# A change to a kernel

A Trainium2 kernel in Tile for eight cores. Each change is traced through the code before it is run; then its result is given, and at the end why.

## The inputs

From the reference program:

~~~python
kernel_name = 'mk_flamingo_gated_d2_seqx_r4_bf2016'
~~~

The reference program's inputs, by name, type and shape, before any split over the cores:

~~~text
x: bfloat16 [16, 256, 256]
ctx_1024: bfloat16 [16, 77, 256]
mask_BxSxS2_ff0: bfloat16 [16, 256, 77]
g_xattn: bfloat16 [2]
g_ffn: bfloat16 [2]
L0_xattn_w_q: bfloat16 [256, 256]
L0_xattn_b_q: bfloat16 [256]
L0_xattn_w_kv: bfloat16 [256, 512]
L0_xattn_b_kv: bfloat16 [512]
L0_xattn_w_out: bfloat16 [256, 256]
L0_xattn_b_out: bfloat16 [256]
L0_ffn_w1: bfloat16 [8, 256, 1024]
L0_ffn_b1: bfloat16 [8, 1024]
L0_ffn_w2: bfloat16 [8, 1024, 256]
L0_ffn_b2: bfloat16 [8, 256]
L0_ffn_wr: bfloat16 [256, 8]
L0_ffn_br: bfloat16 [8]
L1_xattn_wq_kernel: bfloat16 [256, 256]
L1_xattn_wq_bias: bfloat16 [256]
L1_xattn_wk_kernel: bfloat16 [256, 256]
L1_xattn_wk_bias: bfloat16 [256]
L1_xattn_wv_kernel: bfloat16 [256, 256]
L1_xattn_wv_bias: bfloat16 [256]
L1_ffn_Wg: bfloat16 [256, 8]
L1_ffn_bg: bfloat16 [8]
L1_ffn_W1: bfloat16 [8, 256, 256]
L1_ffn_b1: bfloat16 [8, 256]
L1_ffn_W2: bfloat16 [8, 256, 256]
L1_ffn_b2: bfloat16 [8, 256]
~~~

## The kernel

This version passes the check below. Parts that the changes do not touch are left out, as marked.

~~~python
import numpy as np
import concourse.bass as bass
import concourse.tile as tile
from concourse import mybir
from concourse.libnrt import PhysicalAddress, get_dma_mask_from_physical, logical_to_physical_core_id
F32 = mybir.dt.float32
BF = mybir.dt.bfloat16
F16 = mybir.dt.float16
I32 = mybir.dt.int32
U32 = mybir.dt.uint32
AF = mybir.ActivationFunctionType
OP = mybir.AluOpType
AX = mybir.AxisListType
ET = mybir.EngineType
ALL = ("core_a", "core_b", "hbm")
Z = 77
LNEXP = "natural_log_exp_and_others"
E = 8
def input_shard_spec():
    return {
        "x": (ALL, None, None),
        "ctx_1024": (ALL, None, None),
        "mask_BxSxS2_ff0": (ALL, None, None),
    }
def _bf(a):
    import ml_dtypes
    return np.ascontiguousarray(a).astype(ml_dtypes.bfloat16)
def _consts():
    p = np.arange(128)
    ident = np.eye(128)
# ... lines 31 to 37 left out
    big = -1e12
# ... lines 39 to 41 left out
    sgn = np.tile(np.where(np.arange(8) < 4, 1.0, -1.0)[None, :], (128, 1))
    top = np.zeros((128, 8))
    top[0, 4:] = -255
    parts = (("ident", ident), ("orow", np.tile(onerow, (1, 2))), ("m_sz", m_sz), ("_", np.zeros((128, 1))), ("m_zs", m_zs), ("ones", ones), ("tri", tri), ("sgn", sgn), ("top", top))
# ... lines 46 to 56 left out
    cf = np.zeros((128, 16), np.float32)
# ... lines 58 to 61 left out
    return _bf(cb), off, _bf(kr), cf, np.tile(np.arange(512, dtype=np.float16)[None, :], (128, 1)), _bf(hmx)
def kernel(tc, ins, outs, dbg=None):
# ... lines 64 to 71 left out
    with tc.sbuf_pool(name="cst", bufs=1) as cst, tc.sbuf_pool(name="wk", bufs=1) as wk, tc.psum_pool(name="ps", bufs=1) as ps:
        def big(shape=(128, 1024), dt=F32):
            return ps.tile(list(shape), dt, name="big", tag="big", bufs=2)
        def sm(shape=(128, 512), dt=F32):
            return ps.tile(list(shape), dt, name="sm", tag="sm", bufs=2)
        def acc(shape=(128, 512), dt=F32):
            return ps.tile(list(shape), dt, name="acc", tag="acc", bufs=2)
        RB1, RB2 = 0, 64
        rr = "(k p) f -> p k f"
        x = cst.tile([128, 4, 256], BF, name="x")
        nhalf = cst.tile([128, 2], F32, name="nhalf")
        eps = cst.tile([128, 1], F32, name="eps")
        rw = cst.tile([128, 4 * 288 + 3 * 256 + 16], BF, name="rw")
        wz = cst.tile([128, 128], BF, name="wz")
# ... lines 86 to 92 left out
        cb = cst.tile([128, cb_np.shape[1]], BF, name="cb")
        ctx = cst.tile([Z, 2, 256], BF, name="ctx")
# ... lines 95 to 97 left out
        wt = cst.tile([128, 2], F32, name="wt")
        wqp = [cst.tile([128, 2, 288], BF, name=f"wqp{i}") for i in range(2)]
        wkp = [cst.tile([128, 2, 288], BF, name=f"wkp{i}") for i in range(2)]
        wv = [cst.tile([128, 2, 256], BF, name=f"wv{i}") for i in range(2)]
        rows = cst.tile([128, 128], BF, name="rows")
# ... lines 103 to 109 left out
        nc.vector.memset(rw[:, 576:1936], 0.0)
        nc.vector.memset(rows[:], 0.0)
        nc.gpsimd.dma_start(out=wkp[0][:, :, 0:256], in_=ins["L0_xattn_w_kv"][:, 0:256].rearrange(rr, p=128))
        def brow(eng, ap, dst):
            eng.dma_start(out=dst[0:1, 0:256], in_=ap.unsqueeze(0))
        brow(nc.scalar, ins["L0_xattn_b_kv"][0:256], bqk[1])
        nc.scalar.dma_start(out=wqp[0][:, :, 0:256], in_=ins["L0_xattn_w_q"][:, :].rearrange(rr, p=128))
        nc.sync.dma_start(out=x[:, 2:4, :], in_=xv[:, 2:4, :])
        hmx = cst.tile([96, 6, 2 * Z], BF, name="hmx")
        nc.sync.dma_start(out=hmx[:], in_=d_hmx[:, :].rearrange("p (j z) -> p j z", j=6))
        nc.scalar.preload_act_table_set(LNEXP)
        brow(nc.sync, ins["L0_xattn_b_q"][:], bqk[0])
        nc.gpsimd.dma_start(out=wv[0][:], in_=ins["L0_xattn_w_kv"][:, 256:512].rearrange(rr, p=128))
        kbd = [cst.tile([112, 3, 6 if i == 0 else 3, 2, Z], BF, name=f"kbd{i}") for i in range(2)]
        nc.sync.dma_start(out=kbd[0][96:112], in_=d_kr[0])
        nc.sync.dma_start(out=cb[:, 384:], in_=d_cb[:, 384:])
        brow(nc.sync, ins["L0_xattn_b_kv"][256:512], bvb[0])
        msk = cst.tile([128, 4, Z], BF, name="msk")
        gg = cst.tile([128, 4], BF, name="gg")
        nc.sync.dma_start(out=gg[:, 0:2], in_=ins["g_xattn"][:].partition_broadcast(128))
        nc.sync.dma_start(out=gg[:, 2:4], in_=ins["g_ffn"][:].partition_broadcast(128))
        wout = cst.tile([128, 2, 256], BF, name="wout")
# ... lines 132 to 138 left out
        cf = cst.tile([128, 16], F32, name="cf")
        nc.sync.dma_start(out=cf[:], in_=d_cf[:, :])
        startup.__exit__(None, None, None)
        def c(name):
            o, w = cof[name]
            return cb[:, o:o + w]
        ident = c("ident")
        w1 = [cst.tile([128, 2, 1024], BF, name=f"w1_{e}", tag=f"wa{e}") for e in range(E)]
        w2 = [cst.tile([128, 8, 256], BF, name=f"w2_{e}") for e in range(E)]
        wrt = [cst.tile([128, 2, 8], BF, name=f"wrt{i}") for i in range(2)]
        io = cst.tile([128, 512], F16, name="io")
        v1 = cst.tile([128, E, 2, 256], BF, name="v1")
        v2 = cst.tile([128, E, 2, 256], BF, name="v2")
        bw = cst.tile([128, 2, 256], BF, name="bw")
        xs1 = [cst.tile([128, 2, 258], BF, name=f"xs1_{b}") for b in range(2)]
        oh1 = [cst.tile([128, 2, 258], BF, name=f"oh1_{b}") for b in range(2)]
        yE_all = cst.tile([128, 4, 2, 512], BF, name="yE")
        yE4 = [yE_all[:, e] for e in range(4)]
        yE = yE4 + yE4
        xE4 = [cst.tile([128, 2, 512], BF, name=f"xE{e}") for e in range(4)]
        xE = xE4 + xE4
        xs = cst.tile([128, 2, 1024], BF, name="xs")
        ys = cst.tile([128, 2, 1024], BF, name="ys")
        def late_loads():
            nc.sync.dma_start(out=rows[RB1:RB1 + 64, :], in_=ins["L0_ffn_b1"][:, :].rearrange("e (i c) -> (e i) c", c=128))
            nc.sync.dma_start(out=rows[RB2:RB2 + 16, :], in_=ins["L0_ffn_b2"][:, :].rearrange("e (i c) -> (e i) c", c=128))
            brow(nc.sync, ins["L1_xattn_wq_bias"][:], bqk[2])
            nc.sync.dma_start(out=wrt[0][:], in_=ins["L0_ffn_wr"][:, :].rearrange(rr, p=128))
            nc.sync.dma_start(out=brt[0][0:1, :], in_=ins["L0_ffn_br"][:].unsqueeze(0))
            nc.sync.dma_start(out=io[:], in_=d_io[:, :])
            nc.sync.dma_start(out=wqp[1][:, :, 0:256], in_=ins["L1_xattn_wq_kernel"][:, :].rearrange(rr, p=128))
            nc.sync.dma_start(out=kbd[1][96:112], in_=d_kr[1, :, :, 0:3])
            for e in range(E):
                nc.sync.dma_start(out=w1[e][:], in_=ins["L0_ffn_w1"][e].rearrange(rr, p=128))
                nc.sync.dma_start(out=w2[e][:], in_=ins["L0_ffn_w2"][e].rearrange(rr, p=128))
            nc.sync.dma_start(out=wrt[1][:], in_=ins["L1_ffn_Wg"][:, :].rearrange(rr, p=128))
            nc.sync.dma_start(out=brt[1][0:1, :], in_=ins["L1_ffn_bg"][:].unsqueeze(0))
            nc.sync.dma_start(out=bw[0:8, 1, :], in_=ins["L1_ffn_b2"][:, :])
            nc.sync.dma_start(out=v1[:], in_=ins["L1_ffn_W1"][:, :, :].rearrange("e (k p) f -> p e k f", p=128))
            nc.sync.dma_start(out=v2[:], in_=ins["L1_ffn_W2"][:, :, :].rearrange("e (k p) f -> p e k f", p=128))
        def late_fills(after):
            for buf, w in ((yE_all[:].rearrange("p e k n -> p (e k n)"), 4096), (xs[:, 0, 512:1024], 512), (xs[:, 1, 512:1024], 512), (bw[:, 0, :], 256)):
                n = w // 256
                v = buf.rearrange("p (n w) -> p n w", n=n)
                nc.gpsimd.tensor_copy(v[:, :, 0:1], after.unsqueeze(1).broadcast_to([128, n, 1]))
                for j in range(n):
                    nc.gpsimd.memset(v[:, j, :], 0.0)
            nc.sync.dma_start(out=bw[0:8, 0, :], in_=ins["L1_ffn_b1"][:, :])
            for b in range(2):
                nc.gpsimd.memset(xs1[b][:, :, 0:1], 0.0)
                nc.gpsimd.memset(xs1[b][:, :, 257:258], 0.0)
                nc.gpsimd.memset(oh1[b][:, 0, :], 0.0)
        tg = cst.tile([128, 4], F32, name="tg")
        nc.gpsimd.memset(kbd[1][0:96].rearrange("p g j b z -> p (g j b z)"), 0.0)
        bTb = cst.tile([128, 64], F32, name="bTb")
        def bias_cols2():
            pT = sm([128, 128])
            nc.tensor.matmul(pT[:, 0:96], lhsT=rows[:], rhs=ident[:, 0:96], start=True, stop=True)
            nc.vector.tensor_copy(bTb[:, 0:16], pT[:, 64:80])
            nc.vector.tensor_copy(bTb[:, 16:48].rearrange("p (a c) -> p a c", c=2), pT[:, 0:64].rearrange("p (a c) -> p a c", c=4)[:, :, 2:4])
        def warm(n, rhs, lhs=None, pool=None):
            pw = (pool or acc)()
            for _ in range(n):
                nc.tensor.matmul(pw[:, 0:rhs.shape[1]], lhsT=ident if lhs is None else lhs, rhs=rhs, start=True, stop=True, skip_group_check=True)
        def warm_table(fn, src):
            nc.scalar.activation(wt[0:src.shape[0], 0:1], src, fn)
        inv = float(1.0 / np.sqrt(32.0))
        ctxT = cst.tile([128, 2, 2, Z], BF, name="ctxT")
        warm(24, wz[:], wz[:])
        for b in range(2):
            p = sm([128, 2, 128], BF)
            for k in range(2):
                nc.tensor.transpose(p[:, k, 0:Z], ctx[:, b, k * 128:(k + 1) * 128], ident[0:Z, 0:Z])
            nc.scalar.activation(ctxT[:, :, b, :], p[:, :, 0:Z], AF.Identity)
        va = [cst.tile([Z, 2, 16 if i == 0 else 8, 17 if i == 0 else 33], BF, name=f"va{i}") for i in range(2)]
        def prep_k(i, pool, kts):
            d = 16 if i == 0 else 32
            hg = 96 // d
            for g in range(3):
                if i == 0 or g == 0:
                    pp = (sm if i == 0 and g == 2 else pool)()
                p = pp[:, 0:2 * Z] if i == 0 else pp[:, g * 2 * Z:(g + 1) * 2 * Z]
                for k in range(2):
                    nc.tensor.matmul(p[0:96, :], lhsT=wkp[i][:, k, g * 96:(g + 1) * 96], rhs=ctxT[:, k, :, :].rearrange("p b z -> p (b z)"), start=k == 0, stop=False)
                nc.tensor.matmul(p[0:96, :], lhsT=bqk[2 * i + 1][:, g * 96:(g + 1) * 96], rhs=c("orow")[:, 0:2 * Z], start=False, stop=True)
                nh = min(hg, 256 // d - g * hg)
                if i == 0:
                    kt = wk.tile([96, 2 * Z], BF, name="kt", bufs=3)
                    nc.scalar.activation(kt[:], p[0:96, :], AF.Identity)
                    kts.append((kt, nh))
                    yield
            if i == 1:
                for g in range(3):
                    for j in range(min(hg, 8 - g * hg)):
                        nc.scalar.activation(kbd[i][32 * j:32 * j + 32, g, j].rearrange("p b z -> p (b z)"), pp[32 * j:32 * j + 32, g * 2 * Z:(g + 1) * 2 * Z], AF.Identity)
                yield
        def split_k(eng, kts, g):
            kt, nh = kts[g]
            eng.tensor_tensor(
                out=kbd[0][0:96, g, 0:nh].rearrange("p j b z -> p j (b z)"),
                in0=kt[:].unsqueeze(1).broadcast_to([96, nh, 2 * Z]), in1=hmx[:, 0:nh, :], op=OP.mult)
        def prep_v(i, pool):
            d = 16 if i == 0 else 32
            nc.gpsimd.memset(va[i][:, :, :, d:d + 1], 1.0)
            p = pool()
            for b in range(2):
                o = p[0:Z, b * 256:(b + 1) * 256]
                for k in range(2):
                    nc.tensor.matmul(o, lhsT=ctxT[:, k, b, :], rhs=wv[i][:, k, :], start=k == 0, stop=False, skip_group_check=True)
                nc.tensor.matmul(o, lhsT=c("orow")[:, 0:Z], rhs=bvb[i], start=False, stop=True, skip_group_check=True)
            pv = p[0:Z, 0:512].rearrange("z (b h d) -> z b h d", b=2, d=d)
            if i == 0:
# ... lines 251 to 253 left out
        def ln_stats(xin, b, pool=False, order=(0, 1)):
            mv = wk.tile([128, 2, 2], F32, name="mv", bufs=3)
            sts = [wk.tile([128, 6], F32, name="st", bufs=4) for _ in range(2)]
            for t in order:
                nc.vector.bn_stats(sts[t][:], xin[:, 2 * b + t, :])
            for t in range(2):
                nc.vector.bn_aggr(mv[:, t, :], sts[t][:])
            rs = wk.tile([128, 2], F32, name="rs", bufs=3)
            ve = wk.tile([128, 2], F32, name="ve", bufs=3)
            if pool:
                nc.vector.tensor_scalar(ve[:].unsqueeze(2), mv[:, :, 1:2], 1e-5, None, OP.add)
                nc.gpsimd.tensor_tensor(rs[:], ve[:], nhalf[:], OP.pow)
            else:
                nc.scalar.activation(ve[:].unsqueeze(2), mv[:, :, 1:2], AF.Ln, bias=eps[:])
                nc.scalar.activation(rs[:], ve[:], AF.Exp, scale=-0.5)
            return mv, rs
        def ln_norm(xin, b, xn, o, mv, rs):
            for t in range(2):
                nc.vector.tensor_scalar(xn[:, o + t, :], xin[:, 2 * b + t, :], mv[:, t, 0:1], rs[:, t:t + 1], OP.subtract, OP.mult)
        def ln_out(xn, xnT, o, dve, pool=None):
            p = (pool or sm)([128, 2, 256], BF)
            for t in range(2):
                for k in range(2):
                    nc.tensor.transpose(p[:, k, t * 128:(t + 1) * 128], xn[:, o + t, k * 128:(k + 1) * 128], ident)
            if dve:
                nc.vector.tensor_copy(xnT[:, :, o * 128:o * 128 + 256], p[:])
            else:
                nc.scalar.activation(xnT[:, :, o * 128:o * 128 + 256], p[:], AF.Identity)
        lastp = {}
        def attention(i, xin, xout, b):
            H = 16 if i == 0 else 8
            d = 256 // H
            hg = 96 // d
            xn = wk.tile([128, 2, 256], BF, name="xa", bufs=2)
            xnT = wk.tile([128, 2, 256], BF, name="xaT", bufs=2)
            mv, rs = ln_stats(xin, b, i == 0)
            nm = wk.tile([128, 2, 112], BF, name="nm", bufs=2)
# ... lines 291 to 296 left out
            qa = wk.tile([112, 3, 256], BF, name="qa", bufs=2)
            swap = i == 1 and b == 1
            early = i == 1 and b == 0
            def query(g):
                p = acc() if (g < 2 if swap else g == 2) else sm()
                for k in range(2):
                    nc.tensor.matmul(p[0:96, 0:256], lhsT=wqp[i][:, k, g * 96:(g + 1) * 96], rhs=xnT[:, k, :], start=k == 0, stop=False)
                nc.tensor.matmul(p[0:96, 0:256], lhsT=bqk[2 * i][:, g * 96:(g + 1) * 96], rhs=c("orow"), start=False, stop=True)
                if (g == 2 if swap else early and g == 1):
                    nc.vector.tensor_scalar(qa[0:96, g, :], p[0:96, 0:256], inv, None, OP.mult)
                else:
                    nc.scalar.activation(qa[0:96, g, :], p[0:96, 0:256], AF.Identity, scale=1.0 if i == 0 else inv)
# ... lines 309 to 315 left out
            def scores(o, g, nh, tt):
                masked = i == 1 or tt == 0
                nc.tensor.matmul(o, lhsT=qa[0:96, g, tt * 128:(tt + 1) * 128], rhs=kbd[i][0:96, g, 0:nh, b, :], start=True, stop=not masked)
                if masked:
                    m = c("m_sz") if i == 0 else msk1[:, 2 * b + tt, :]
                    nc.tensor.matmul(o, lhsT=ident, rhs=m.unsqueeze(1).broadcast_to([128, nh, Z]), start=False, stop=True)
# ... lines 322 to 359 left out
            pt = wk.tile([Z, H, 256], BF, name="pt", tag="pt", bufs=2)
# ... lines 361 to 375 left out
            ao = wk.tile([128, 2, 256], BF, name="ao", bufs=2)
            pvs, rcs = [], {}
            def weigh(tt):
                p = acc()
                pv = p[:, 0:H * (d + 1)].rearrange("p (h e) -> p h e", e=d + 1)
                for h in range(H):
                    nc.tensor.matmul(pv[:, h, :], lhsT=pt[:, h, tt * 128:(tt + 1) * 128], rhs=va[i][:, b, h, :], start=True, stop=True, skip_group_check=True)
                pvs.append(pv)
            def scale(tt):
                pv, t = pvs[tt], 2 * b + tt
                if i == 0 or tt == 0:
                    for u in ((tt,) if i == 0 else (0, 1)):
                        rcs[u] = wk.tile([128, 16], F32, name="rc", bufs=4)
                        nc.vector.reciprocal(rcs[u][:, 0:H].unsqueeze(2), pvs[u][:, :, d:d + 1])
                rc = rcs[tt]
                if i == 0:
                    nc.vector.tensor_tensor(ao[:, tt, :].rearrange("p (h d) -> p h d", d=d), pv[:, :, 0:d], rc[:, 0:H].unsqueeze(2).broadcast_to([128, H, d]), OP.mult)
                else:
                    af = wk.tile([128, 256], F32, name="af", bufs=2)
                    nc.vector.tensor_tensor(af[:].rearrange("p (h d) -> p h d", d=d), pv[:, :, 0:d], rc[:, 0:H].unsqueeze(2).broadcast_to([128, H, d]), OP.mult)
                    (nc.vector if tt else nc.gpsimd).tensor_tensor(xout[:, t, :], af[:], xin[:, t, :], OP.add)
            weigh(0)
            yield "V0"
            if b == 0 and i == 0:
                scale(0)
                yield "W0"
# ... lines 402 to 408 left out
            if i == 0:
                pp = sm([128, 2, 2, 128], BF)
                for tt in range(2):
                    for k in range(2):
                        nc.tensor.transpose(pp[:, tt, k, :], ao[:, tt, k * 128:(k + 1) * 128], ident)
                aoT = wk.tile([128, 2, 2, 128], BF, name="aoT", bufs=2)
                nc.vector.tensor_copy(aoT[:], pp[:])
                po = sm([128, 2, 256])
                for tt in range(2):
                    nc.tensor.matmul(po[:, tt, :], lhsT=c("orow")[:, 0:128], rhs=bo, start=tt == 0, stop=False, skip_group_check=True)
                yield "P"
                for tt in range(2):
                    for k in range(2):
                        nc.tensor.matmul(po[:, tt, :], lhsT=aoT[:, tt, k, :], rhs=wout[:, k, :], start=False, stop=k == 1, skip_group_check=True)
                yield "G"
                sl = slice(2 * b, 2 * b + 2)
                nc.vector.scalar_tensor_tensor(out=xout[:, sl, :], in0=po[:], scalar=tg[:, 0:1], in1=xin[:, sl, :], op0=OP.mult, op1=OP.add)
            yield "F"
        def route(i, b, xnT, m8, ix, o):
            pl = sm([128, 2, 8])
            for t in range(2):
                u = o + t
                for k in range(2):
                    nc.tensor.matmul(pl[:, t, :], lhsT=xnT[:, k, u * 128:(u + 1) * 128], rhs=wrt[i][:, k, :], start=k == 0, stop=False)
                nc.tensor.matmul(pl[:, t, :], lhsT=c("orow")[:, 0:128], rhs=brt[i], start=False, stop=True)
            for t in range(2):
                nc.vector.max(m8[:, 2 * b + t, :], pl[:, t, :])
                nc.vector.max_index(ix[:, 2 * b + t, :], m8[:, 2 * b + t, :], pl[:, t, :])
        def moe1(xin, xout, b):
            xn = wk.tile([128, 2, 256], BF, name="xa", bufs=2)
            xnT = wk.tile([128, 2, 256], BF, name="xaT", bufs=2)
            m8 = wk.tile([128, 4, 8], F32, name="m8", bufs=2)
            ix = wk.tile([128, 4, 8], U32, name="ix", bufs=2)
            sel = wk.tile([128, 2, 24], BF, name="sel1", bufs=2)
            slot = wk.tile([128, 2], F32, name="slot1", bufs=2)
            late = cst.tile([128, 8, 256], BF, name=f"late{b}", tag=f"wa{4 + b}")
            perm, permT, ys1, ysT = (late[:, 2 * j:2 * j + 2, :] for j in range(4))
            ohS, ohT = oh1[b][:, 0, :], oh1[b][0:8, 1, 1:257]
            h = wk.tile([128, 2, 258], BF, name="h1", bufs=2)
            xs = xs1[b]
            sl = slice(2 * b, 2 * b + 2)
            v = {}
            def stats():
                v["mv"], v["rs"] = ln_stats(xin, b, True, (1, 0))
            def norm():
                ln_norm(xin, b, xn, 0, v["mv"], v["rs"])
            def trans():
                ln_out(xn, xnT, 0, b == 1)
            def routes():
                route(1, b, xnT, m8, ix, 0)
            def places():
                iob = cf[:, 0:8].unsqueeze(1).broadcast_to([128, 2, 8])
                ixb = ix[:, sl, 0:1].broadcast_to([128, 2, 8])
                nc.vector.tensor_tensor(sel[:, :, 8:16], iob, ixb, OP.is_equal)
                nc.vector.tensor_tensor(sel[:, :, 0:4], iob[:, :, 0:4], ixb[:, :, 0:4], OP.is_gt)
                nc.vector.tensor_tensor(sel[:, :, 4:8], ixb[:, :, 4:8], iob[:, :, 4:8], OP.is_gt)
                nc.vector.tensor_tensor(sel[:, :, 16:24], sel[:, :, 8:16], c("sgn").unsqueeze(1).broadcast_to([128, 2, 8]), OP.mult)
                pc = sm([128, 8])
                for t in range(2):
                    for j in range(2):
                        nc.tensor.matmul(pc[:], lhsT=c("ones"), rhs=sel[:, t, 8 * j:8 * j + 8], start=t + j == 0, stop=t + j == 2)
                cnt = wk.tile([128, 8], I32, name="cnt1", bufs=2)
                nc.vector.tensor_scalar(cnt[:], pc[:], 1.0, None, OP.add)
                pr = sm([128, 2, 8])
                for t in range(2):
                    nc.tensor.matmul(pr[:], lhsT=c("ones"), rhs=sel[:, t, 0:8].unsqueeze(1).broadcast_to([128, 2, 8]), start=t == 0, stop=False, skip_group_check=True)
                nc.tensor.matmul(pr[:, 1, :], lhsT=c("ones"), rhs=sel[:, 0, 8:16], start=False, stop=False, skip_group_check=True)
                nc.tensor.matmul(pr[:], lhsT=c("orow")[:, 0:128], rhs=c("top").unsqueeze(1).broadcast_to([128, 2, 8]), start=False, stop=False, skip_group_check=True)
                nc.tensor.matmul(pr[:], lhsT=c("tri"), rhs=sel[:, :, 8:16], start=False, stop=True, skip_group_check=True)
                v["cnt"], v["pr"] = cnt, pr
            def slots():
                pos = wk.tile([128, 2, 8], F32, name="pos1", bufs=2)
                nc.vector.tensor_tensor(pos[:], v["pr"][:], sel[:, :, 16:24], OP.mult)
                nc.vector.tensor_reduce(slot[:], pos[:], AX.X, OP.add)
            def perms():
                for t in range(2):
                    nc.vector.tensor_scalar(perm[:, t, :], io[:, 0:256], slot[:, t:t + 1], None, OP.is_equal)
                sl16 = wk.tile([128, 2], BF, name="sl1", bufs=2)
                nc.gpsimd.tensor_copy(sl16[:], slot[:])
                v["sl"] = sl16
            def loads():
                _, cv = nc.values_load_multi_w_load_instructions(v["cnt"][0:1, 0:8], engines=(ET.PE,), min_val=1, max_val=257, skip_runtime_bounds_check_because="prefix counts over 256 tokens, plus 1")
                one = (1, 1)
                for e in range(0, E, 4):
                    nc.tensor.move_shape([nc.tensor.shape_register(8 * b + e + j) for j in range(4)], [[(1 if e == 0 else -1, cv[e + j]), one, one, one] for j in range(4)])
            def sort():
                for k in range(2):
                    p = acc([128, 256])
                    for t in range(2):
                        nc.tensor.matmul(p[:], lhsT=xn[:, t, k * 128:(k + 1) * 128], rhs=perm[:, t, :], start=t == 0, stop=t == 1)
                    if k:
                        nc.scalar.activation(xs[:, 1, 1:257], p[:], AF.Identity)
                    else:
                        nc.vector.tensor_copy(xs[:, 0, 1:257], p[:])
                p = big([128, 2, 256])
                for t in range(2):
                    nc.tensor.matmul(p[0:8, 0, :], lhsT=sel[:, t, 8:16], rhs=perm[:, t, :], start=t == 0, stop=t == 1, skip_group_check=True)
                for t in range(2):
                    nc.tensor.matmul(p[0:8, 1, t * 128:(t + 1) * 128], lhsT=sel[:, t, 8:16], rhs=ident, start=True, stop=True, skip_group_check=True)
                nc.scalar.activation(oh1[b][0:8, :, 1:257], p[0:8], AF.Identity)
            def lists():
                p = sm([128, 2, 128])
                for t in range(2):
                    nc.tensor.matmul(p[:, t, :], lhsT=v["sl"][:, t:t + 1].broadcast_to([128, 128]), rhs=ident, start=True, stop=True, skip_group_check=True)
                slb = wk.tile([128, 256], F16, name="slb1", bufs=2)
                nc.scalar.activation(slb[:], p[:].rearrange("p t s -> p (t s)"), AF.Identity)
                for q in range(2):
                    nc.gpsimd.tensor_scalar(permT[:, q, :], slb[:], cf[:, 8 + q:9 + q], None, OP.is_equal)
            def experts(o, w, cols, src, bias):
                for e in (3, 2, 1, 0, 4, 5, 6, 7):
                    sp = nc.tensor.shape_register(8 * b + e)
                    turn = (lambda a: a) if e < 4 else (lambda a: a[:, ::-1])
                    for k in range(2):
                        nc.tensor.matmul(turn(o[:, 0:258]).shape_from_register(sp), lhsT=w[:, e, k, cols], rhs=turn(src[:, k, :]).shape_from_register(sp), start=k == 0, stop=k == 1 and not bias, skip_group_check=True)
                    if bias:
                        nc.tensor.matmul(turn(o[:, 0:258]).shape_from_register(sp), lhsT=bw[:, 0, cols], rhs=turn(ohS).shape_from_register(sp), start=False, stop=True, skip_group_check=True)
            def up(it):
                ph = big()
                experts(ph, v1, slice(it * 128, it * 128 + 128), xs, True)
                nc.scalar.activation(h[:, it, :], ph[:, 0:258], AF.Gelu)
            def down(f):
                py = acc()
                experts(py, v2, slice(f * 128, f * 128 + 128), h, False)
                nc.scalar.activation(ys1[:, f, :], py[:, 1:257], AF.Identity)
            def turned():
                p = sm([128, 2, 2, 128], BF)
                for f in range(2):
                    for q in range(2):
                        nc.tensor.transpose(p[:, q, f, :], ys1[:, f, q * 128:(q + 1) * 128], ident)
                nc.vector.tensor_copy(ysT, p[:].rearrange("p q f c -> p q (f c)"))
            def finish(t):
                y = sm([128, 256])
                for q in range(2):
                    nc.tensor.matmul(y[:], lhsT=permT[:, q, t * 128:(t + 1) * 128], rhs=ysT[:, q, :], start=q == 0, stop=False)
                nc.tensor.matmul(y[:], lhsT=ohT[:, t * 128:(t + 1) * 128], rhs=bw[0:8, 1, :], start=False, stop=True)
                nc.vector.scalar_tensor_tensor(out=xout[2 * b + t][:], in0=y[:], scalar=tg[:, 3:4], in1=xin[:, 2 * b + t, :], op0=OP.mult, op1=OP.add)
            st = {"S": stats, "N": norm, "T": trans, "R": routes, "A": places, "B": slots, "P": perms, "L": loads, "X": sort, "I": lists, "V": turned}
            for q in range(2):
                st[f"U{q}"] = lambda q=q: up(q)
                st[f"D{q}"] = lambda q=q: down(q)
                st[f"Y{q}"] = lambda q=q: finish(q)
            return st
        def moe0_in(xin, b, st):
            if b == 0:
                st["xn"] = wk.tile([128, 4, 256], BF, name="xn", bufs=1)
                st["xnT"] = wk.tile([128, 2, 512], BF, name="xnT", bufs=2)
                st["m8"] = wk.tile([128, 4, 8], F32, name="m8", bufs=2)
                st["ix"] = wk.tile([128, 4, 8], U32, name="ix", bufs=2)
            mv, rs = ln_stats(xin, b)
            st["rs"] = rs[:, 0:1]
            yield "S"
            ln_norm(xin, b, st["xn"], 2 * b, mv, rs)
            yield "N"
            ln_out(st["xn"], st["xnT"], 2 * b, b == 1)
            yield "T"
            route(0, b, st["xnT"], st["m8"], st["ix"], 2 * b)
            yield "R"
        def moe0(xin, xout, stt):
            nit = 8
            xn, m8, ix = stt["xn"], stt["m8"], stt["ix"]
            sel = wk.tile([128, 4, 16], BF, name="sel", bufs=2)
            iob = cf[:, 0:8].unsqueeze(1).broadcast_to([128, 4, 8])
            ixb = ix[:, :, 0:1].broadcast_to([128, 4, 8])
            nc.vector.tensor_tensor(sel[:, :, 0:8], iob, ixb, OP.is_gt)
            nc.vector.tensor_tensor(sel[:, :, 8:16], iob, ixb, OP.is_equal)
            gs = wk.tile([128, 4], F32, name="gs", bufs=2)
            gd = wk.tile([128, 4], F32, name="gd")
            nc.vector.tensor_tensor(gd[:].unsqueeze(2), m8[:, :, 1:2], m8[:, :, 0:1], OP.subtract)
            nc.scalar.activation(gd[:], gd[:], AF.Exp)
            warm_table(AF.Gelu, gd[:, 0:1])
            pc = sm([128, 512])
            for t in range(4):
                nc.tensor.matmul(pc[:, 0:16], lhsT=c("ones"), rhs=sel[:, t, :], start=t == 0, stop=t == 3)
            cnt = wk.tile([128, 16], I32, name="cnt", bufs=2)
# ... lines 583 to 590 left out
            pos = wk.tile([128, 4, 8], F32, name="pos", bufs=2)
            nc.vector.tensor_tensor(pos[:], pr[:], sel[:, :, 8:16], OP.mult)
            slot = wk.tile([128, 4], F32, name="slot", bufs=2)
            nc.vector.tensor_reduce(slot[:], pos[:], AX.X, OP.add)
            sl16 = wk.tile([128, 4], F16, name="sl16", bufs=2)
            nc.vector.tensor_copy(sl16[:], slot[:])
            perm = wk.tile([128, 4, 512], BF, name="perm", tag="perm", bufs=1)
# ... lines 598 to 606 left out
            gi = wk.tile([128, 4], F32, name="gi")
# ... lines 608 to 613 left out
            def window(e):
                eng = nc.vector if e < 4 else nc.gpsimd
                eng.tensor_copy(xE[e][:], xs[:, :, bass.ds(ov[e], 512)])
# ... lines 617 to 622 left out
            for e in range(0, E, 4):
                nc.vector.move_shape([nc.vector.shape_register(e + j) for j in range(4)], [[(1, cv[e + j]), one, one, one] for j in range(4)])
            def up(e, hT):
                sp, sz = nc.tensor.shape_register(2 * e), nc.tensor.shape_register(2 * e + 1)
                sa, sa2 = nc.scalar.shape_register(2 * e), nc.scalar.shape_register(2 * e + 1)
                def mm(o, it, start):
                    for k in range(2):
                        nc.tensor.matmul(o.shape_from_register(sp), lhsT=w1[e][:, k, it * 128:(it + 1) * 128], rhs=(xE[e][:, k, :] if e else xs[:, k, 0:512]).shape_from_register(sp), start=start and k == 0, stop=k == 1)
                for i4 in range(0, nit, 4):
                    pb = big((128, 2, 512))
                    for j in range(2):
                        r = RB1 + e * nit + i4 + j
                        nc.tensor.matmul(pb[:, j, :].shape_from_register(sp), lhsT=rows[:], rhs=ident[:, r:r + 1].broadcast_to([128, 512]).shape_from_register(sz), start=True, stop=False)
                        mm(pb[:, j, :], i4 + j, False)
                    nc.scalar.activation(hT[:, i4:i4 + 2, :].shape_from_register(sa2), pb[:].shape_from_register(sa2), AF.Gelu)
                    yield
                    for j in (2, 3):
                        p1 = sm()
                        mm(p1[:], i4 + j, True)
                        nc.scalar.activation(hT[:, i4 + j, :].shape_from_register(sa), p1[:].shape_from_register(sa), AF.Gelu, bias=bTb[:, 14 + e * 4 + i4 // 2 + j:15 + e * 4 + i4 // 2 + j])
                        yield
            def down(e, hT):
                sp, sv = nc.tensor.shape_register(2 * e), nc.vector.shape_register(e)
                for f in range(2):
                    py = acc()
                    for it in range(nit):
                        nc.tensor.matmul(py[:].shape_from_register(sp), lhsT=w2[e][:, it, f * 128:(f + 1) * 128], rhs=hT[:, it, :].shape_from_register(sp), start=it == 0, stop=it == nit - 1)
                        if it == nit // 2 - 1:
                            yield
                    nc.vector.tensor_scalar((yE[e][:, f, :] if e else ys[:, f, 0:512]).shape_from_register(sv), py[:].shape_from_register(sv), bTb[:, e * 2 + f:e * 2 + f + 1], None, OP.add)
                    yield
                if e:
                    nc.vector.tensor_copy(ys[:, :, bass.ds(ov[e], 512)], yE[e])
                yield
            hTs = [wk.tile([128, nit, 512], BF, name="hT", tag="pt", bufs=2)]
# ... lines 658 to 664 left out
            slb = wk.tile([128, 512], F16, name="slb", bufs=1)
            nc.vector.tensor_copy(slb[:], p[:])
            permT = wk.tile([128, 4, 512], BF, name="permT", bufs=1)
            for q in range(4):
                nc.vector.tensor_scalar(permT[:, q, :], slb[:], cf[:, 8 + q:9 + q], None, OP.is_equal)
            for e in range(E):
                dn = down(e, hTs[e])
                if e + 1 < E:
                    if e + 4 < E:
                        window(e + 4)
                    hTs.append(wk.tile([128, nit, 512], BF, name="hT", tag="pt", bufs=2))
# ... lines 676 to 682 left out
            ysT = wk.tile([128, 4, 256], BF, name="ysT", tag="perm", bufs=1)
# ... lines 684 to 705 left out
        def steps(*gens):
            for g in gens:
                next(g, None)
        def run(gens, text):
            for w in text.split():
                g = gens[int(w[0])]
                got = g[w[1:]]() or w[1:] if isinstance(g, dict) else next(g)
                assert got == w[1:], (w, got)
        x1 = cst.tile([128, 4, 256], F32, name="x1", tag="xr", bufs=2)
        msk1 = cst.tile([128, 4, Z], BF, name="msk1")
        mskT = cst.tile([Z, 2, 256], BF, name="mskT")
        def prep_m():
            nc.gpsimd.tensor_scalar(msk1[:], msk[:], -1e9, None, OP.mult)
            p = big([128, 2, 256], BF)
            for b in range(2):
                for t in range(2):
                    nc.tensor.transpose(p[0:Z, b, t * 128:(t + 1) * 128], msk1[:, 2 * b + t, :], ident)
            nc.scalar.activation(mskT[:], p[0:Z], AF.Identity)
        ag = (attention(0, x, x1, 0), attention(0, x, x1, 1))
        with tc.manual_schedule(engines={ET.DVE, ET.Activation, ET.PE, ET.Pool}):
            run(ag, "0S 0N")
            warm(5, wz[:], wz[:])
            kts = []
            k0 = prep_k(0, acc, kts)
            steps(k0, k0)
            warm(3, wz[:], wz[:])
            run(ag, "0T")
            steps(k0)
            warm(4, wz[:], wz[:])
            split_k(nc.vector, kts, 0)
            run(ag, "1S")
            split_k(nc.gpsimd, kts, 2)
            run(ag, "0q0 0q1 0Q")
            split_k(nc.vector, kts, 1)
            run(ag, "1N")
            run(ag, "0C 1T 0D 1q0 1q1 1Q 0M 1C1 0E1 1C2 0E2 1C3 1C4 0E3 1C5 1D 1M")
            prep_v(0, sm)
            nc.scalar.activation(tg[:], gg[:], AF.Exp, scale=2.0)
            nc.vector.tensor_scalar(tg[:], tg[:], 1.0, None, OP.add)
            nc.vector.reciprocal(tg[:], tg[:])
            nc.vector.tensor_scalar(tg[:], tg[:], -2.0, 1.0, OP.mult, OP.add)
            run(ag, "0E4 1E1 1E2 0V0 0W0 1E3 0V1 0W1 1E4")
            late_loads()
            st0 = {}
            ag += (moe0_in(x1, 0, st0), moe0_in(x1, 1, st0))
            run(ag, "0P 0G 0F 1V0 1V1 1W0 1W1 2S 1P 1G 2N 1F 2T 3S 2R")
            for _ in prep_k(1, big, None):
                pass
            prep_v(1, big)
            run(ag, "3N 3T")
            prep_m()
            warm(3, ident)
            bias_cols2()
            run(ag, "3R")
            warm(10, ident)
            x2 = cst.tile([128, 4, 256], F32, name="x2", tag="xr", bufs=2)
            g0 = moe0(x1, x2, st0)
            next(g0)
        late_fills(st0["rs"])
        if dbg is not None:
            nc.gpsimd.dma_start(out=dbg["x1"][:, :, :].rearrange("t p f -> p t f"), in_=x1[:])
        next(g0)
        x3 = cst.tile([128, 4, 256], F32, name="x3", tag="xr", bufs=2)
        mine = [cst.tile([128, 256], BF, name=f"mine{t}") for t in range(4)]
        every = [cst.tile([128, 7, 256], BF, name=f"every{t}", tag=f"wa{t}") for t in range(4)]
        with tc.collective(replica_groups=[list(range(8))], shared_outs=[v[:] for v in every], sems=4) as cc:
            with tc.manual_schedule(engines={ET.DVE, ET.Activation, ET.PE, ET.Pool}):
                ag = (attention(1, x2, x3, 0), attention(1, x2, x3, 1), moe1(x3, mine, 0), moe1(x3, mine, 1))
                wide = c("orow")
                next(g0)
                run(ag, "0S")
                next(g0)
                wide = c("orow")
                run(ag, "0N 0T 0q0 1S 0q1 1N 0C 0Q 1T 0D 1q0 0M 1q1 1C1 0E1 0E2 1C2 1Q 1C3 1C4 1C5 1D 0V0 0V1 1M")
                warm(6, wide, pool=big)
                run(ag, "0W0 0W1 1E1 2S 1E2 2N 2T 1V0 1V1 1W0 1W1")
                warm_table(AF.Gelu, lastp[1][0:Z, 7, 255:256])
                run(ag, "3S 2R")
                warm(10, wide, pool=big)
                run(ag, "2A 3N 2B 3T 2L 2P 3R 2X 3A 2U0 3B 3P 3X 3L 2U1 2D0 3U0 2D1 3U1 2I 3I 3D0 3D1 2V 2Y0 2Y1 3V 3Y0 3Y1")
            if dbg is not None:
                nc.gpsimd.dma_start(out=dbg["x2"][:, :, :].rearrange("t p f -> p t f"), in_=x2[:])
                nc.gpsimd.dma_start(out=dbg["x3"][:, :, :].rearrange("t p f -> p t f"), in_=x3[:])
            for arm in tc.SwitchCoreId([ET.Pool, ET.SP]):
                par = arm.node_id_4
                first = arm.logical - arm.logical % 8
                phys = [logical_to_physical_core_id(first % 128 + r, par, trn_type="TRN2") for r in range(8)]
                rank = arm.logical % 8
                if rank:
                    pa = PhysicalAddress.from_phys(phys[0], node_id=par)
                    for t in range(4):
                        cc.remote_dma(every[t][:, rank - 1, :], mine[t][:], remote_sem=cc.sems[t], pid=pa.pnc, routing_id=pa.rid, dma_engine_mask=get_dma_mask_from_physical(phys[rank], phys[0]))
                else:
                    cc.wait_entry_barrier(synchronizes=[v[:] for v in every])
                    inc = sum(bin(get_dma_mask_from_physical(phys[r], phys[0])).count("1") for r in range(1, 8))
                    ov = out[:, :, :].rearrange("(r b) (t p) f -> p r b t f", r=8, p=128)
                    for t in range(4):
                        if t == 2:
                            for u in range(2):
                                cc.wait_inc(cc.sems[u], inc, acquire=[every[u][:]])
                                nc.sync.dma_start(out=ov[:, 1:8, u // 2, u % 2, :], in_=every[u][:])
                        nc.sync.dma_start(out=ov[:, 0, t // 2, t % 2, :], in_=mine[t][:])
                    for t in range(2, 4):
                        cc.wait_inc(cc.sems[t], inc, acquire=[every[t][:]])
                        nc.sync.dma_start(out=ov[:, 1:8, t // 2, t % 2, :], in_=every[t][:])
~~~

## The check

Each version is built for the chip and then run in the instruction-level simulator with its race detector on. The run must end, and the outputs must be finite and agree with the reference within bounds. A version can fail by a data race, a semaphore race, a deadlock, NaN or inf, wrong values, a read of memory that it has not written, or a refusal by the build. The simulator fills memory that was never written with NaN and refuses most reads of bytes that still belong to an earlier tile. Tile gives a tile its slot at its first write; tiles of one tag take their slots in the order in which the code first writes them, while other ready work may be reordered; a deadlock over slots is found when the kernel is built.

## Change 1, to the kernel above

~~~diff
--- before.py
+++ after.py
@@ -150,8 +150,8 @@
         v1 = cst.tile([128, E, 2, 256], BF, name="v1")
         v2 = cst.tile([128, E, 2, 256], BF, name="v2")
         bw = cst.tile([128, 2, 256], BF, name="bw")
-        xs1 = [cst.tile([128, 2, 258], BF, name=f"xs1_{b}") for b in range(2)]
-        oh1 = [cst.tile([128, 2, 258], BF, name=f"oh1_{b}") for b in range(2)]
+        xs1 = cst.tile([128, 2, 258], BF, name="xs1")
+        oh1 = cst.tile([128, 2, 258], BF, name="oh1")
         yE_all = cst.tile([128, 4, 2, 512], BF, name="yE")
         yE4 = [yE_all[:, e] for e in range(4)]
         yE = yE4 + yE4
@@ -161,6 +161,7 @@
         ys = cst.tile([128, 2, 1024], BF, name="ys")
         def late_loads():
             nc.sync.dma_start(out=rows[RB1:RB1 + 64, :], in_=ins["L0_ffn_b1"][:, :].rearrange("e (i c) -> (e i) c", c=128))
+            nc.sync.dma_start(out=rows[80:96, :], in_=ins["L1_ffn_b1"][:, :].rearrange("e (i c) -> (e i) c", c=128))
             nc.sync.dma_start(out=rows[RB2:RB2 + 16, :], in_=ins["L0_ffn_b2"][:, :].rearrange("e (i c) -> (e i) c", c=128))
             brow(nc.sync, ins["L1_xattn_wq_bias"][:], bqk[2])
             nc.sync.dma_start(out=wrt[0][:], in_=ins["L0_ffn_wr"][:, :].rearrange(rr, p=128))
@@ -184,10 +185,9 @@
                 for j in range(n):
                     nc.gpsimd.memset(v[:, j, :], 0.0)
             nc.sync.dma_start(out=bw[0:8, 0, :], in_=ins["L1_ffn_b1"][:, :])
-            for b in range(2):
-                nc.gpsimd.memset(xs1[b][:, :, 0:1], 0.0)
-                nc.gpsimd.memset(xs1[b][:, :, 257:258], 0.0)
-                nc.gpsimd.memset(oh1[b][:, 0, :], 0.0)
+            nc.gpsimd.memset(xs1[:, :, 0:1], 0.0)
+            nc.gpsimd.memset(xs1[:, :, 257:258], 0.0)
+            nc.gpsimd.memset(oh1[:, 0, :], 0.0)
         tg = cst.tile([128, 4], F32, name="tg")
         nc.gpsimd.memset(kbd[1][0:96].rearrange("p g j b z -> p (g j b z)"), 0.0)
         bTb = cst.tile([128, 64], F32, name="bTb")
@@ -195,6 +195,7 @@
             pT = sm([128, 128])
             nc.tensor.matmul(pT[:, 0:96], lhsT=rows[:], rhs=ident[:, 0:96], start=True, stop=True)
             nc.vector.tensor_copy(bTb[:, 0:16], pT[:, 64:80])
+            nc.vector.tensor_copy(bTb[:, 48:64], pT[:, 80:96])
             nc.vector.tensor_copy(bTb[:, 16:48].rearrange("p (a c) -> p a c", c=2), pT[:, 0:64].rearrange("p (a c) -> p a c", c=4)[:, :, 2:4])
         def warm(n, rhs, lhs=None, pool=None):
             pw = (pool or acc)()
@@ -434,6 +435,78 @@
             for t in range(2):
                 nc.vector.max(m8[:, 2 * b + t, :], pl[:, t, :])
                 nc.vector.max_index(ix[:, 2 * b + t, :], m8[:, 2 * b + t, :], pl[:, t, :])
+        def moe1_dense(xin, xout, b):
+            xn = wk.tile([128, 2, 256], BF, name="xa", bufs=2)
+            xnT = wk.tile([128, 2, 256], BF, name="xaT", bufs=2)
+            mk = cst.tile([128, E, 256], BF, name="mk", tag="wa4")
+            selT = wk.tile([8, 256], BF, name="selT")
+            ixr = wk.tile([128, 256], BF, name="ixr", bufs=2)
+            ixf = wk.tile([128, 2], BF, name="ixf", bufs=2)
+            sl = slice(2 * b, 2 * b + 2)
+            v = {}
+            def stats():
+                v["mv"], v["rs"] = ln_stats(xin, b, True, (1, 0))
+            def norm():
+                ln_norm(xin, b, xn, 0, v["mv"], v["rs"])
+            def trans():
+                ln_out(xn, xnT, 0, b == 1)
+            def routes():
+                m8 = wk.tile([128, 4, 8], F32, name="m8", bufs=2)
+                ix = wk.tile([128, 4, 8], U32, name="ix", bufs=2)
+                route(1, b, xnT, m8, ix, 0)
+                nc.vector.tensor_copy(ixf[:].unsqueeze(2), ix[:, sl, 0:1])
+            def spread():
+                p = sm([128, 2, 128])
+                for t in range(2):
+                    nc.tensor.matmul(p[:, t, :], lhsT=ixf[:, t:t + 1].broadcast_to([128, 128]), rhs=ident, start=True, stop=True, skip_group_check=True)
+                nc.vector.tensor_copy(ixr[:], p[:].rearrange("p t s -> p (t s)"))
+            def onehot():
+                nc.vector.tensor_scalar(selT[:], ixr[0:8, :], cf[0:8, 8:9], None, OP.is_equal)
+            def up(e2):
+                if e2 == 0:
+                    v["hE"] = wk.tile([128, E, 2, 256], BF, name="hE", tag="pt", bufs=2)
+                hE = v["hE"]
+                ph = big((128, 2, 2, 256))
+                for j in range(2):
+                    e = 2 * e2 + j
+                    for it in range(2):
+                        for k in range(2):
+                            nc.tensor.matmul(ph[:, j, it, :], lhsT=v1[:, e, k, it * 128:(it + 1) * 128], rhs=xnT[:, k, :], start=k == 0, stop=k == 1, skip_group_check=True)
+                for j in range(2):
+                    e = 2 * e2 + j
+                    for it in range(2):
+                        nc.scalar.activation(hE[:, e, it, :], ph[:, j, it, :], AF.Gelu, bias=bTb[:, 48 + 2 * e + it:49 + 2 * e + it])
+            def gate(e):
+                hE = v["hE"]
+                nc.vector.tensor_scalar(mk[:, e, :], ixr[:], float(e), None, OP.is_equal)
+                nc.vector.tensor_tensor(hE[:, e], hE[:, e], mk[:, e, :].unsqueeze(1).broadcast_to([128, 2, 256]), OP.mult)
+            def down(e2, t):
+                if e2 == 0:
+                    v["y", t] = acc([128, 256])
+                y = v["y", t]
+                last = e2 == E // 2 - 1
+                if last:
+                    nc.tensor.matmul(y[:], lhsT=selT[:, t * 128:(t + 1) * 128], rhs=bw[0:8, 1, :], start=False, stop=False, skip_group_check=True)
+                for e in (2 * e2, 2 * e2 + 1):
+                    for it in range(2):
+                        nc.tensor.matmul(y[:], lhsT=v["hE"][:, e, it, t * 128:(t + 1) * 128], rhs=v2[:, e, it, :], start=e == 0 and it == 0, stop=last and e % 2 == 1 and it == 1, skip_group_check=True)
+            def downs(e2):
+                down(e2, 0)
+                if e2:
+                    down(e2 - 1, 1)
+                if e2 == E // 2 - 1:
+                    down(e2, 1)
+            def finish(t):
+                nc.vector.scalar_tensor_tensor(out=xout[2 * b + t][:], in0=v["y", t][:], scalar=tg[:, 3:4], in1=xin[:, 2 * b + t, :], op0=OP.mult, op1=OP.add)
+            st = {"S": stats, "N": norm, "T": trans, "R": routes, "K": spread, "O": onehot}
+            for q in range(E // 2):
+                st[f"U{q}"] = lambda q=q: up(q)
+                st[f"G{2 * q}"] = lambda q=q: gate(2 * q)
+                st[f"G{2 * q + 1}"] = lambda q=q: gate(2 * q + 1)
+                st[f"D{q}"] = lambda q=q: downs(q)
+            for t in range(2):
+                st[f"Y{t}"] = lambda t=t: finish(t)
+            return st
         def moe1(xin, xout, b):
             xn = wk.tile([128, 2, 256], BF, name="xa", bufs=2)
             xnT = wk.tile([128, 2, 256], BF, name="xaT", bufs=2)
@@ -443,9 +516,9 @@
             slot = wk.tile([128, 2], F32, name="slot1", bufs=2)
             late = cst.tile([128, 8, 256], BF, name=f"late{b}", tag=f"wa{4 + b}")
             perm, permT, ys1, ysT = (late[:, 2 * j:2 * j + 2, :] for j in range(4))
-            ohS, ohT = oh1[b][:, 0, :], oh1[b][0:8, 1, 1:257]
+            ohS, ohT = oh1[:, 0, :], oh1[0:8, 1, 1:257]
             h = wk.tile([128, 2, 258], BF, name="h1", bufs=2)
-            xs = xs1[b]
+            xs = xs1
             sl = slice(2 * b, 2 * b + 2)
             v = {}
             def stats():
@@ -505,7 +578,7 @@
                     nc.tensor.matmul(p[0:8, 0, :], lhsT=sel[:, t, 8:16], rhs=perm[:, t, :], start=t == 0, stop=t == 1, skip_group_check=True)
                 for t in range(2):
                     nc.tensor.matmul(p[0:8, 1, t * 128:(t + 1) * 128], lhsT=sel[:, t, 8:16], rhs=ident, start=True, stop=True, skip_group_check=True)
-                nc.scalar.activation(oh1[b][0:8, :, 1:257], p[0:8], AF.Identity)
+                nc.scalar.activation(oh1[0:8, :, 1:257], p[0:8], AF.Identity)
             def lists():
                 p = sm([128, 2, 128])
                 for t in range(2):
@@ -770,7 +843,7 @@
         every = [cst.tile([128, 7, 256], BF, name=f"every{t}", tag=f"wa{t}") for t in range(4)]
         with tc.collective(replica_groups=[list(range(8))], shared_outs=[v[:] for v in every], sems=4) as cc:
             with tc.manual_schedule(engines={ET.DVE, ET.Activation, ET.PE, ET.Pool}):
-                ag = (attention(1, x2, x3, 0), attention(1, x2, x3, 1), moe1(x3, mine, 0), moe1(x3, mine, 1))
+                ag = (attention(1, x2, x3, 0), attention(1, x2, x3, 1), moe1_dense(x3, mine, 0), moe1(x3, mine, 1))
                 wide = c("orow")
                 next(g0)
                 run(ag, "0S")
@@ -780,9 +853,7 @@
                 warm(6, wide, pool=big)
                 run(ag, "0W0 0W1 1E1 2S 1E2 2N 2T 1V0 1V1 1W0 1W1")
                 warm_table(AF.Gelu, lastp[1][0:Z, 7, 255:256])
-                run(ag, "3S 2R")
-                warm(10, wide, pool=big)
-                run(ag, "2A 3N 2B 3T 2L 2P 3R 2X 3A 2U0 3B 3P 3X 3L 2U1 2D0 3U0 2D1 3U1 2I 3I 3D0 3D1 2V 2Y0 2Y1 3V 3Y0 3Y1")
+                run(ag, "2U0 3S 2R 2U1 2K 2U2 3N 2O 2G0 3T 2G1 2U3 3R 2D0 3A 2G2 3L 3B 3P 2G3 2D1 3X 2G4 2G5 2D2 3I 3U0 2G6 2G7 3U1 2D3 3D0 3D1 2Y0 2Y1 3V 3Y0 3Y1")
             if dbg is not None:
                 nc.gpsimd.dma_start(out=dbg["x2"][:, :, :].rearrange("t p f -> p t f"), in_=x2[:])
                 nc.gpsimd.dma_start(out=dbg["x3"][:, :, :].rearrange("t p f -> p t f"), in_=x3[:])
~~~

### Trace

1. The hunks, in order.
 - `xs1`, `oh1`: from two tiles each to one [128,2,258] BF tile each.
 - `late_loads`: new DMA of `L1_ffn_b1` into `rows[80:96, :]`.
 - `late_fills`: edge memsets on the single `xs1` and `oh1`.
 - `bias_cols2`: new copy `pT[:, 80:96]` to `bTb[:, 48:64]`.
 - `moe1_dense`: new tiles `mk` (tag `wa4`), `selT`, `ixr`, `ixf`, `hE` (tag `pt`), and PSUM tags `sm`, `big`, `acc`.
 - `moe1`: uses the single `xs1` and `oh1`.
 - Collective phase: `ag[2]` is now `moe1_dense(x3, mine, 0)`; `warm(10, wide, pool=big)` goes; a new step string interleaves branches 2 and 3.

2. Single `xs1`/`oh1`. Could two branches share them? Only `moe1(x3, mine, 1)` is still built, and `moe1_dense` names neither. The columns 0 and 257 and `oh1[:, 0, :]` are still zeroed in `late_fills`. One user, so no conflict.

3. Bias columns. `L1_ffn_b1` is [8,256], since it also fills `bw[0:8, 0, :]`; split by 128 it gives 16 rows, and `rows[80:96]` is 16 partitions. The ranges 0:64, 64:80 and 80:96 are disjoint. `pT[:, 0:96]` multiplies `rows` by `ident[:, 0:96]`, so column n is row n of `rows`. Column 80 + 2e + it lands in `bTb` column 48 + 2e + it. The old reads of `bTb` end at 14 + 28 + 2 + 3 + 1 = 48. `late_loads` is written before `bias_cols2`, so Tile orders DMA before matmul. The read in `up`, `bTb[:, 48 + 2 * e + it:49 + 2 * e + it]`, ends at 64 for e=7, it=1, the tile's width.

4. SBUF tags. `mk` is 8·256·2 = 4096 bytes, as was `w1[4]` (2·1024·2 = 4096) in tag `wa4`. `hE` is 8·2·256·2 = 8192 bytes; `hT` in tag `pt` is 8·512·2 = 8192. `selT` and two `ixr` add about 1.5 KiB, and dropping one `xs1` and one `oh1` gives back about 2 KiB. Does `hE` find a `pt` slot? At 2U0 it follows the two attention tiles; the first of these is last read by the printed `weigh` at 0V1, which precedes 2U0 on PE. The left-out parts of `attention` are not guessed at. Nothing printed blocks it.

5. Routing values. `route` writes `m8` and `ix` at indices 0 and 1 for b=0, and `ix[:, sl, 0:1]` reads 0:2. The indices 0 to 7 are exact in BF. In `spread`, a broadcast `ixf` column against `ident` gives `ixf[n]` on every partition. `selT` compares with `cf[0:8, 8:9]`; `_consts` is partly left out, but the printed `permT` comparison with `cf[:, 8 + q]` uses it as the slot index of the partition. `gate` multiplies `hE[:, e]` in place by a mask of the same token axis; both operands are SBUF and start at partition 0, so the quadrant hang that the Trainium skill describes under VectorE does not apply.

6. `up` in PSUM. `big((128, 2, 2, 256))` is 4096 bytes, two banks; each `ph[:, j]` is one bank of 2 KiB. Does `start` for it=1 spoil it=0? By the Trainium skill's PSUM page, `first_mm` clears bits over the bank and not data. The it=0 group has finished both k trips by then, so its sums stay. The total of 2·2 + 2 + 2 = 8 banks is unchanged.

7. `acc` in `downs`, run by hand. `acc` has `bufs=2`.
 - 2D0, `downs(0)`: `down(0, 0)` executes `v["y", t] = acc([128, 256])` for t=0. y0 takes one slot at its first matmul.
 - 2D1, `downs(1)`: `down(1, 0)` adds e=2,3 to y0; `down(0, 1)` allocates y1 and writes it. y1 takes the other slot once it is free.
 - 2D2: `down(2, 0)`, `down(1, 1)`.
 - 2D3: `down(3, 0)`, `down(2, 1)`, `down(3, 1)`; only these carry e=6,7 and the last `stop`.
 - The last readers are `finish(0)` and `finish(1)`, at 2Y0 and 2Y1.
 So both slots are live from 2D1 to 2Y0.

8. Who else takes `acc` in that span? The string reads `2G3 2D1 3X 2G4 2G5 2D2 3I 3U0 2G6 2G7 3U1 2D3 3D0 3D1 2Y0 2Y1`. 3X is `sort`, whose first act is `p = acc([128, 256])` followed by a PE matmul into it, and it does this twice, for k=0 and k=1. That is the third live `acc` tile.

9. Can 3X obtain a slot? It needs y0 released, hence 2Y0: `in0=v["y", t][:]`. 2Y0 reads y0 after the matmuls of 2D2 and 2D3. These are PE instructions, written after 3X, inside `tc.manual_schedule(engines={ET.DVE, ET.Activation, ET.PE, ET.Pool})`, which lists PE and DVE, so they keep written order behind the sort matmul. The cycle is: sort matmul waits for an `acc` slot; the slot waits for 2Y0; 2Y0 waits for 2D3; 2D3 waits behind the sort matmul on PE. Taking y1's slot instead leads to 2Y1 and the same 2D3.

10. Does some line break the cycle? An older `acc` tile cannot help: y0 and y1 occupy both slots, and earlier tiles had to be gone for y1 to be written. Reordering is no way out here, because the engines are fixed; and sort cannot take y1's slot first, because tiles of one tag are first written in code order, and y1 is first written at 2D1, before 3X. DVE is stuck as well: the k=0 copy in `sort` stands ahead of 2G4, and 2D2 needs the gated `hE` of e=4,5.

11. 3D0 and 3D1 also take `acc` before 2Y0. Is that a second cycle? 2Y0 is on DVE, and its matmuls at 2D3 precede 3D0 on PE, so PE would merely wait for 2Y0 and 2Y1. That pair alone would close; only 3X does not.

12. The remaining places. Every word has a key (`K`, `O`, `U0`–`U3`, `G0`–`G7`, `D0`–`D3`, `Y0`, `Y1`), and each step returns None, so the assertion in `run` holds. The `selT` matmul has 8 partitions on both sides with `bw[0:8, 1, :]`, and starts neither group anew. Removing the warm matmuls removes no value that anything reads.

13. Weighing: routing, bias, mask and SBUF space hold on the printed lines. The cycle over the two `acc` slots is certain on every schedule and is met when slots are assigned, before any run. The forecast is that the build finds a deadlock at the sort step of branch 3.

Verdict before the run: it deadlocks (chance of passing: 3 in 100).

### Result

The version deadlocked.

~~~text
concourse.bass_interp.DeadlockException: Deadlock detected!
Tile acc_1911 (needed by I-1912, InstMatmult from kernel.py::571) is waiting for a slot of tag 'acc' (without tag= or offset=, a tile's tag is its name) of pool 'ps' (bufs=2); all of that tag's slots are held by acc_1844, acc_1906.
If the tiles on a line above must be live at the same time, raise bufs= for their tag or give some of them another tag.
Core 0, ins I-1913, InstMatmult from kernel.py::571 deadlocked waiting for instruction I-1912, InstMatmult from kernel.py::571 to start in instruction I-1913
Core 0, ins I-1914, InstTensorCopy from kernel.py::575 deadlocked waiting for instruction I-1913, InstMatmult from kernel.py::571 to complete in instruction I-1914
Core 0, ins I-1916, InstMatmult from kernel.py::571 deadlocked waiting for instruction I-1912, InstMatmult from kernel.py::571 to start in instruction I-1916
Core 0, ins I-1918, InstActivation from kernel.py::573 deadlocked waiting for instruction I-1917, InstMatmult from kernel.py::571 to complete in instruction I-1918
Core 0, ins I-1918, InstActivation from kernel.py::573 deadlocked waiting for instruction I-1912, InstMatmult from kernel.py::571 to start in instruction I-1918
Core 0, ins I-1920, InstMatmult from kernel.py::578 deadlocked waiting for instruction I-1917, InstMatmult from kernel.py::571 to start in instruction I-1920
Core 0, ins I-1921, InstMatmult from kernel.py::578 deadlocked waiting for instruction I-1920, InstMatmult from /
~~~

## Trying a fix

Steps 7 to 10 found it: acc_1911 (I-1912, line 571) is the sort tile at 3X; acc_1844 and acc_1906 are `y0` and `y1`. The message is cut after line 578. Moving 3X before 2D1 leaves sort one slot; 2Y0 and 2Y1 move before 3D0, whose tiles reuse theirs.

~~~diff
--- before.py
+++ after.py
@@ -854,5 +854,5 @@
                 run(ag, "0W0 0W1 1E1 2S 1E2 2N 2T 1V0 1V1 1W0 1W1")
                 warm_table(AF.Gelu, lastp[1][0:Z, 7, 255:256])
-                run(ag, "2U0 3S 2R 2U1 2K 2U2 3N 2O 2G0 3T 2G1 2U3 3R 2D0 3A 2G2 3L 3B 3P 2G3 2D1 3X 2G4 2G5 2D2 3I 3U0 2G6 2G7 3U1 2D3 3D0 3D1 2Y0 2Y1 3V 3Y0 3Y1")
+                run(ag, "2U0 3S 2R 2U1 2K 2U2 3N 2O 2G0 3T 2G1 2U3 3R 2D0 3A 2G2 3L 3B 3P 2G3 3X 2D1 2G4 2G5 2D2 3I 3U0 2G6 2G7 3U1 2D3 2Y0 2Y1 3D0 3D1 3V 3Y0 3Y1")
             if dbg is not None:
                 nc.gpsimd.dma_start(out=dbg["x2"][:, :, :].rearrange("t p f -> p t f"), in_=x2[:])
~~~

At 3X only `y0` is live, so the two sort tiles pass through the other slot in turn, and `y1` takes it after the k=1 copy. `perm`, `xn` and `sel` are ready by then. 2Y0 and 2Y1 follow the last matmuls and free both slots for 3D0 and 3D1. No space is added. What remains is a numerical or left-out-line fault in the new dense branch, hidden so far by the deadlock. Chance of passing: 88 in 100.

The patched version passed the check.

The run confirms that the new step order clears the deadlock with every part of change 1 but its step order kept; the patched version was not run on a chip. The patch cures the fault. In the new order sort's k=1 matmuls wait for the k=0 copy, and 2D1 waits behind sort on PE. Moving 2Y0 and 2Y1 changes no single engine's order, as 3D0 and 3D1 have no DVE work; no run tested that move alone.

## Why change 1 failed

The rule, from the code and the message: tag `acc` of pool `ps` has `bufs=2`, and a slot comes back only after its tile's last use, for `y0` and `y1` their last reader. A third tile of the tag must therefore not be first written while two are open, if the readers that close them depend on work queued behind that write.

Before the change, each `acc` tile of this phase's `moe1` steps was copied out within its own step, so none was held across 3X.

On a chip. The build stops while the instructions are being ordered, so no program exists and nothing reaches a chip.

The trace in hindsight. The forecast was right. Step 7 decided it by running `downs` trip by trip and finding both slots live from 2D1 to 2Y0; steps 8 and 9 closed the cycle with 3X. The message bears out step 10, down to the DVE copy that it named as stuck.

Step 11, that 3D0 and 3D1 would merely wait, was not run in its own written order, since the patched version puts 2Y0 and 2Y1 before them; but that changes no single engine's order. Steps 4 and 5 touched left-out lines of `attention` and `_consts` and gave only what printed lines show. The trace named no second fault, and the patched version's pass supports what it concluded on bias, routing and space.

To carry over. When a change keeps accumulators or other tiles open across several steps of an interleaved schedule, list every other tile of the same tag first written between their first write and last read. Compare the number live with `bufs`, and check whether the releasing reader depends on work queued behind the waiting matmul.
